# A change to a kernel

A Trainium2 kernel in raw Bass. Each change is traced through the code before it is run; then its result is given, and at the end why.

## The inputs

From the reference program:

~~~python
kernel_name = 'mk_adaln_d2_jaxref_r4_bd8e20'
~~~

The reference program's inputs, by name, type and shape:

~~~text
L0_attn_x: float32 [4, 1024, 256]
L0_attn_Wq: float32 [256, 256]
L0_attn_bq: float32 [256]
L0_attn_Wk: float32 [256, 256]
L0_attn_bk: float32 [256]
L0_attn_Wv: float32 [256, 256]
L0_attn_bv: float32 [256]
L0_attn_Wbeta: float32 [16, 256]
L0_attn_bbeta: float32 [16]
L0_attn_Wo: float32 [256, 256]
L0_attn_bo: float32 [256]
L0_attn_wq_conv: float32 [256, 4]
L0_attn_bq_conv: float32 [256]
L0_attn_wk_conv: float32 [256, 4]
L0_attn_bk_conv: float32 [256]
L0_attn_wv_conv: float32 [256, 4]
L0_attn_bv_conv: float32 [256]
L0_attn_norm_w: float32 [16]
L0_ffn_router_w: float32 [256, 16]
L0_ffn_wg_r: float32 [16, 256, 64]
L0_ffn_wu_r: float32 [16, 256, 64]
L0_ffn_wd_r: float32 [16, 64, 256]
L0_ffn_wg_s: float32 [2, 256, 128]
L0_ffn_wu_s: float32 [2, 256, 128]
L0_ffn_wd_s: float32 [2, 128, 256]
L0_c: float32 [4, 256]
L0_wmod: float32 [256, 1536]
L1_attn_W_in: float32 [256, 256]
L1_attn_b_in: float32 [256]
L1_attn_W_qkva: float32 [2048, 256]
L1_attn_b_qkva: float32 [2048]
L1_attn_W_y: float32 [256, 512]
L1_attn_b_y: float32 [256]
L1_attn_W_out: float32 [256, 256]
L1_attn_b_out: float32 [256]
L1_attn_h0_re: float32 [8, 32, 32]
L1_attn_h0_im: float32 [8, 32, 32]
L1_ffn_uzman_embeddings: float32 [8, 256]
L1_ffn_W1: float32 [8, 256, 1024]
L1_ffn_b1: float32 [8, 1024]
L1_ffn_W2: float32 [8, 1024, 256]
L1_ffn_b2: float32 [8, 256]
L1_ffn_onbellek_durumu: float32 [8]
L1_c: float32 [4, 256]
L1_wmod: float32 [256, 1536]
~~~

## The kernel

This version passes the check below. Parts that the changes do not touch are left out, as marked.

~~~python
import itertools
from contextlib import ExitStack
import numpy as np
import concourse.bass as bass
from concourse import mybir
F32 = mybir.dt.float32
I32 = mybir.dt.int32
U32 = mybir.dt.uint32
ALU = mybir.AluOpType
ACT = mybir.ActivationFunctionType
AX = mybir.AxisListType
P = 128
B, L, D = 4, 1024, 256
KC = D // P
SEG = 128
NSEG = L // SEG
# ... lines 17 to 21 left out
TILES0 = (E0 * MID0 + SHARED0) // P
SHARED_TILES = SHARED0 // P
ROUTED0 = TILES0 - SHARED_TILES
DOWN0 = [(0, 4), (4, 8), (8, 10)]
# ... lines 26 to 31 left out
BLK = 32
# ... lines 33 to 39 left out
UP0_AT, DOWN0_AT = 0, TILES0 // 2
V_AT = DOWN0_AT + len(DOWN0)
QKA_AT = V_AT + 1
Y_AT = QKA_AT + 3
EXPERT_AT = Y_AT + 1
EXPERT_LOADS = [(w, e, half) for e in range(E1) for w in range(2) for half in range(2)]
LOADS = EXPERT_AT + len(EXPERT_LOADS)
CH = 32
# ... lines 48 to 53 stand in the diff
COLS = {}
def column_layout():
    at = 0
# ... lines 57 to 63 left out
def const_layout():
    at = 0
    for name, n in (("ident", P), ("ones16", P), ("ones", P), ("head_of", HP), ("rev16", 16), ("rev8", 8),
# ... lines 67 to 73 left out
class Signal:
    def __init__(self, handle, rest, nxt, pre):
        self.handle, self.rest, self.nxt, self.pre, self.count = handle, rest, nxt, pre, 0
    def base(self, seg):
        return self.rest * max(seg, 0) + self.nxt * min(max(seg + 1, 0), NSEG) + self.pre * min(max(seg - PRE, 0), NSEG)
def build(nc, ins, out):
    with ExitStack() as ctx:
# ... lines 81 to 95 left out
        shift_scale = sb("shift_scale", [P, 2, 4, KC, B])
        gates = sb("gates", [P, 2, 2, B, D])
        emb_rnorm = sb("emb_rnorm", [P, E1])
        before = sb("before", [P, P])
# ... lines 100 to 121 left out
        ident = const("ident")
        sel = const("sel")[0:E0].rearrange("p (c j) -> p c j", c=ROUTED0)
        X = sb("X", [P, B, D])
        xn = sb("xn", [P, B, D])
        hT = sb("hT", [P, KC, B, SEG])
        ln_stats = sb("ln_stats", [P, B, 6])
        ln_mv = sb("ln_mv", [P, B, 2])
        ln_var = sb("ln_var", [P, B])
        ln_std = sb("ln_std", [P, B])
        ln_rstd = sb("ln_rstd", [P, B])
# ... lines 132 to 146 left out
        arena = sb("arena", [P, ARENA])
# ... lines 148 to 177 left out
        hid0, o = carve(o, [P, TILES0, B, SEG])
# ... lines 179 to 236 left out
        bank = [banks_[:, i, :] for i in range(8)]
        signals = []
        def signal(name, rest=0, nxt=0, pre=0):
            s = Signal(ctx.enter_context(nc.semaphore(name)), rest, nxt, pre)
            signals.append(s)
            return s
# ... lines 243 to 255 left out
        ring_in = [signal(f"ring_in{i}", rest=16 * len(range(i, EXPERT_AT, SLOTS))) for i in range(SLOTS)]
        h_out = signal("h_out", rest=16 * 2 * B)
        n_out = signal("n_out", nxt=16)
# ... lines 259 to 270 stand in the diff
        na_ok = signal("na_ok", nxt=16)
        sub_ok = signal("sub_ok", nxt=1)
# ... lines 273 to 281 left out
        hid0_ok = signal("hid0_ok", rest=10)
        res_taken = signal("res_taken")
        x_done = signal("x_done", rest=6)
# ... lines 285 to 294 left out
        rt_var = signal("rt_var", rest=1)
        rt_gap = signal("rt_gap", rest=1)
# ... lines 297 to 303 stand in the diff
        v_tok_mm = signal("v_tok_mm", pre=2)
        beta_mm = signal("beta_mm", pre=1)
# ... lines 306 to 309 left out
        wt_mm = signal("wt_mm", nxt=2)
        ws_mm = signal("ws_mm", nxt=8)
# ... lines 312 to 318 stand in the diff
        up_mm = signal("up_mm", rest=10)
        down0_used = signal("down0_used", rest=2)
# ... lines 321 to 330 left out
        act_step = signal("act_step")
        pre_root = signal("pre_root", pre=1)
# ... lines 333 to 340 stand in the diff
        par_ok = signal("par_ok", pre=4)
        k_tok_ok = signal("k_tok_ok", pre=2)
# ... lines 343 to 362 left out
        zeroed = signal("zeroed", rest=6)
# ... lines 364 to 383 left out
        def up(s, who=None):
            s.count += 1
            if who is not None:
                last[who] = s
            return s.handle, 1
# ... lines 389 to 414 left out
        def _(sp):
# ... lines 416 to 427 left out
            def turn(seg, rest, nxt, pre):
                def at(s, k):
                    return s.handle, s.base(seg) + k
                if seg == PRE:
                    sp.wait_ge(started.handle, 4)
                    sp.sem_inc(seg_open.handle, 1)
                def load_next():
                    sp.dma_start(X_next, x_seg[seg + 2:seg + 3].rearrange("a p b d -> (a p) b d")).then_inc(*up16(x_next_in))
                if pre and not rest:
                    if nxt:
                        sp.wait_ge(pre_tr.handle, pre_tr.base(seg - 1) + KC)
                    load_next()
                def load(n):
                    if n >= SLOTS:
                        was = n - SLOTS
                        if was < DOWN0_AT:
# ... lines 444 to 450 stand in the diff
                            free = at(plane_mm, 4 * (was - QKA_AT + 1))
                        else:
                            free = at(y3_mm, KC)
                        sp.wait_ge(*free)
                    sp.dma_start(ring[:, n % SLOTS, :], ins["w_ring"][n]).then_inc(*up16(ring_in[n % SLOTS]))
                if rest:
# ... lines 457 to 463 stand in the diff
                if nxt:
                    sp.wait_ge(*at(na_ok, 16))
# ... lines 466 to 475 left out
                if nxt:
                    sp.wait_ge(*at(sub_ok, 1))
# ... lines 478 to 487 left out
                if rest:
                    sp.wait_ge(*at(x_done, 6))
                    sp.dma_start(x_d[seg:seg + 1].rearrange("a p b d -> (a p) b d"), X[:, :, :]).then_inc(*up16(x_out))
                counted(seg, [x_in, x_next_in, x_out, n_out, n_in, u_out, u_in, *ring_in])
# ... lines 492 to 520 left out
            sp.wait_ge(h_out.handle, h_out.base(NSEG))
# ... lines 522 to 539 left out
            sp.wait_ge(x_out.handle, x_out.base(NSEG))
# ... lines 541 to 550 left out
        def _(act):
# ... lines 552 to 557 left out
            act.activation(emb_rnorm[:, :], bank[1][:, 0:E1], ACT.Sqrt).then_inc(emb_root.handle, 1)
            act.wait_ge(emb_root.handle, 1)
            act.sem_inc(started.handle, 1)
            def turn(seg, rest, nxt, pre):
                def at(s, k):
                    return s.handle, s.base(seg) + k
                def settle():
                    s = last[me]
                    act.wait_ge(s.handle, s.count)
                if seg == PRE:
                    act.wait_ge(seg_open.handle, 1)
                def norm_root(n):
                    act.wait_ge(*at(ln_var_ok, n + 1))
                    act.activation(ln_std[:, :], ln_var[:, :], ACT.Sqrt).then_inc(*up(ln_root, me))
                def norm_modulate(n, blk, which, base=0):
                    act.wait_ge(*at(ln_tr, n + 1))
                    for k in range(KC):
                        for b in range(B):
                            ins_ = act.activation(hT[:, k, b, :], bank[base + k][:, b * SEG:(b + 1) * SEG], ACT.Identity,
# ... lines 577 to 585 stand in the diff
                        for b in range(B):
                            ins_ = act.activation(hT_next[:, k, b, :], bank[2 + k][:, b * SEG:(b + 1) * SEG], ACT.Identity,
                                                  bias=shift_scale[:, 0, 0, k, b:b + 1],
                                                  scale=shift_scale[:, 0, 1, k, b:b + 1])
                    ins_.then_inc(*up(pre_hT, me))
                def take_projection(i, k):
# ... lines 592 to 595 left out
                    act.activation(PX[:, k, :, PAST:], bank[2 + k][:, :].rearrange("p (b t) -> p b t", b=B),
                                   ACT.Identity, bias=col("bqkv", n)).then_inc(*up(px_ok, me))
# ... lines 598 to 614 left out
                def key_root():
                    act.wait_ge(*at(nrm, 1))
                    act.activation(norms[:, 0].rearrange("p k b h -> p (k b h)"), bank[2][:, 0:KC * B * HC], ACT.Sqrt)\
                        .then_inc(*up(k_root, me))
                def query_root():
                    act.wait_ge(*at(nrm, 2))
                    act.activation(q_norm[:, :, :, :].rearrange("p k b h -> p (k b h)"), bank[3][:, 0:KC * B * HC], ACT.Sqrt)\
                        .then_inc(*up(q_root, me))
                def spread_queries():
                    for e in range(2):
                        for k in range(KC):
                            act.activation(EXP[:, 2 + e, k], Qc[:, k], ACT.Copy, scale=parity[:, e:e + 1])\
                                .then_inc(*up(par_ok, me))
                def take_scaled_keys(k):
                    act.wait_ge(*at(kpT_mm, k + 1))
                    act.activation(KpT[:, k].rearrange("p b t -> p (b t)"), bank[2 + k][:, :], ACT.Copy)
                    for e in range(2):
                        ins_ = act.activation(EXP[:, e, k].rearrange("p b t -> p (b t)"), bank[2 + k][:, :], ACT.Copy,
                                              scale=parity[:, e:e + 1])
# ... lines 634 to 638 left out
                if rest:
                    norm_root(0)
                if rest:
                    norm_modulate(0, 0, 2, 4)
                    act.wait_ge(*at(logit_sub, 1))
                    act.activation(lg[:, 1], lg[:, 0], ACT.Exp).then_inc(*up(exp_ok, me))
                    for i in range(TILES0):
                        act.wait_ge(*at(gate_mm, i + 1))
                        if i >= 2:
# ... lines 648 to 654 stand in the diff
                                       bias=col("b_in", k)).then_inc(*up(u_ok, me))
                    def mag_sqrt(hg):
                        act.wait_ge(*at(mag_ok, hg + 1))
                        act.activation(t2[:, 0], t1[:, 0], ACT.Sqrt).then_inc(*up(mag_root, me))
                    for hg in range(HG):
                        Q3, K2, TT = Q3s[hg], K2s[hg], TTs[hg]
                        for c in range(6):
# ... lines 662 to 665 left out
                            act.activation(dst, bank[n % 4][:, :], ACT.Identity, bias=col("b_qka", n))\
                                .then_inc(*up(plane_ok, me))
                            if c == 3:
                                act.wait_ge(*at(plane_ok, n + 1))
                                act.activation(Q3[:, 0], Q3[:, 2], ACT.Copy, scale=-1.0).then_inc(*up(q_neg, me))
# ... lines 671 to 673 left out
                    for b in range(B):
# ... lines 675 to 678 left out
                        act.activation(V3[:, b, :, 0, :], made[:, :, 1], ACT.Copy, scale=-1.0).then_inc(*up(v3_ok, me))
# ... lines 680 to 686 left out
                    def lay_near(hg):
                        act.wait_ge(*at(block_ok, 2 * (INNER - 1) + hg + 1))
                        for pair in range(2):
                            for n in range(NCH):
                                blk = slice(BLK * n, BLK * n + BLK)
                                ins_ = act.activation(score_pairs[hg][pair][blk, :, :, :, blk].rearrange("p h b r t -> p (h b r) t"),
                                                      nears[hg][blk, 2 * pair:2 * pair + 2].rearrange("p h b r t -> p (h b r) t"),
# ... lines 694 to 721 left out
                    def take_blocks(k, hg):
# ... lines 723 to 726 left out
                        for n in range(NCH):
                            blk = slice(BLK * n, BLK * n + BLK)
# ... lines 729 to 732 left out
                            elif k < INNER:
                                laid_ = raws[hg][blk].rearrange("p (h g t) -> p h g t", h=HP, t=half)
                            else:
                                laid_ = nears[hg][blk].rearrange("p h b r t -> p h (b r) t")[0:half, :, :, half:]
# ... lines 737 to 755 left out
                    if pre:
                        act.wait_ge(*at(pre_var, 1))
                        act.activation(ln_std[:, :], ln_var[:, :], ACT.Sqrt).then_inc(*up(pre_root, me))
# ... lines 759 to 765 left out
                    for k in range(KC):
                        act.wait_ge(*at(y3_mm, k + 1))
                        act.activation(y3T[:, k].rearrange("p b t -> p (b t)"), bank[k][:, :], ACT.Silu,
                                       bias=col("b_y", k)).then_inc(*up(y3_ok, me))
                elif pre:
                    act.wait_ge(*at(pre_var, 1))
                    act.activation(ln_std[:, :], ln_var[:, :], ACT.Sqrt).then_inc(*up(pre_root, me))
                    next_columns()
# ... lines 774 to 780 stand in the diff
                if nxt:
                    act.wait_ge(*at(tx_mm, 1))
                    for j in range(NCH):
                        act.activation(XX[:, :, j].rearrange("p x h e -> p h x e"),
# ... lines 785 to 791 stand in the diff
                if nxt:
                    for k in range(KC):
# ... lines 794 to 801 left out
                if rest:
                    act.wait_ge(*at(rt_var, 1))
                    act.activation(rs[:, 1], rs[:, 0], ACT.Sqrt).then_inc(*up(rt_root, me))
# ... lines 805 to 824 left out
                if nxt:
                    act.wait_ge(*at(o_var, 1))
                    act.activation(o_sum[:, 2], o_sum[:, 1], ACT.Sqrt).then_inc(*up(root, me))
# ... lines 828 to 842 left out
            for i in range(TILES1):
                for pair in range(HT1 // 2):
# ... lines 845 to 847 left out
                    for half in range(2):
                        t = 2 * pair + half
                        ins_ = act.activation(hid1[:, i % 2, t], bank[pair][:, half * T1:(half + 1) * T1], ACT.Gelu,
                                              bias=b1[:, i % 2, t:t + 1])
                    ins_.then_inc(*up(hid1_ok))
        @block.vector
        def _(dve):
# ... lines 855 to 893 left out
            for n in range(NCH):
                blk = slice(BLK * n, BLK * n + BLK)
# ... lines 896 to 914 left out
            def turn(seg, rest, nxt, pre):
                def at(s, k):
                    return s.handle, s.base(seg) + k
                def settle():
                    s = last[me]
                    dve.wait_ge(s.handle, s.count)
                def step(ins_):
                    ins_.then_inc(*up(dve_step, me))
                    settle()
                def norm_sums(rows_, ready):
                    if me in last:
                        settle()
                    for b in range(B):
                        ins_ = dve.bn_stats(ln_stats[:, b, :], rows_[:, b, :])
                    step(ins_)
                    for b in range(B):
                        ins_ = dve.bn_aggr(ln_mv[:, b, :], ln_stats[:, b, :])
                    step(ins_)
                    dve.tensor_scalar(ln_var[:, :], ln_mv[:, :, 1], 1e-5, None, ALU.add).then_inc(*up(ready, me))
                def norm_rows(rows_, out_, done):
                    step(dve.reciprocal(ln_rstd[:, :], ln_std[:, :]))
                    for b in range(B):
                        ins_ = dve.tensor_scalar(out_[:, b, :], rows_[:, b, :], ln_mv[:, b, 0:1], ln_rstd[:, b:b + 1],
                                                 ALU.subtract, ALU.mult)
                    ins_.then_inc(*up(done, me))
                def layer_norm(n):
                    norm_sums(X, ln_var_ok)
                    dve.wait_ge(*at(ln_root, n + 1))
                    norm_rows(X, xn, xn_ok)
# ... lines 944 to 946 left out
                    dve.wait_ge(*at(pre_root, 1))
                    norm_rows(X_next, X_next, pre_rows)
# ... lines 949 to 955 stand in the diff
                            step(dve.tensor_tensor(xn[:, two], y, g, ALU.mult))
                        else:
                            step(dve.tensor_tensor(xn[:, two], y, row(bias).unsqueeze(1).to_broadcast([P, 2, D]),
                                                   ALU.add))
                            step(dve.tensor_tensor(xn[:, two], xn[:, two], g, ALU.mult))
                        dve.tensor_tensor(X[:, two], X[:, two], xn[:, two], ALU.add).then_inc(*up(x_done, me))
                if seg == PRE:
# ... lines 963 to 965 left out
                def substitute(first, end):
                    for t in range(first, end):
                        for c in range(2):
                            part = sub_prod[:, c, 0:t * t].rearrange("p (j s) -> p j s", s=t)
                            dve.wait_ge(*at(sub_mul, 2 * (t - 1) + c + 1))
                            dve.tensor_reduce(Usub[:, c, 0:t, t], part, AX.X, ALU.add).then_inc(*up(sub_sum, me))
                    settle()
                def chunk_rows(c):
                    q = slice(CH * c, CH * c + CH)
                    for k in range(KC):
                        dve.wait_ge(*at(ws_mm, KC * c + k + 1))
                        dve.tensor_tensor(Zc[q, k].rearrange("p j (h e) -> p j h e", e=HD0),
                                          XX[q, 0, :, k * HC:(k + 1) * HC],
                                          bank[6 + k][q, :].rearrange("p (j h e) -> p j h e", j=NCH, e=HD0), ALU.subtract)\
# ... lines 980 to 986 left out
                def conv(i, first, end):
                    z = CONV_ORDER[i]
                    y = (Kc, Q_next, Vc)[z]
                    if first == 0:
# ... lines 991 to 995 left out
                    for tap in range(first, end):
                        out_ = Qc if z == 1 and tap == TAPS - 1 else y
                        for k in range(KC):
# ... lines 999 to 1003 left out
                            else:
                                dve.wait_ge(dve_step.handle, dve_step.count - 1)
                                ins_ = dve.scalar_tensor_tensor(out_[:, k], PX[:, k, :, tap:tap + SEG],
                                                                col("w_conv", 4 * n + tap), y[:, k], ALU.mult, ALU.add)
                            ins_.then_inc(*up(dve_step, me))
# ... lines 1009 to 1064 left out
                if rest:
                    dve.wait_ge(*at(ln_root, 1))
# ... lines 1067 to 1069 left out
                if rest:
                    def wide(v, n):
                        return v.unsqueeze(2).to_broadcast([P, B, n])
                    def pick(best, hot, scores, tie, rev, s1, s2, m):
# ... lines 1074 to 1082 left out
                        step(dve.tensor_reduce(m, s2, AX.X, ALU.max))
                        step(dve.tensor_tensor(hot, s2, wide(m, n), ALU.is_equal))
                    def hidden_tile(i):
                        h = hid0[:, i].rearrange("p b t -> p (b t)")
# ... lines 1087 to 1093 left out
                        ins_.then_inc(*up(hid0_ok, me))
                    dve.wait_ge(*at(router, 1))
                    logits = bank[2][:, 0:B * E0].rearrange("p (b e) -> p b e", b=B)
                    step(dve.tensor_reduce(sm[:, 0], logits, AX.X, ALU.max))
                    dve.tensor_tensor(lg[:, 0], logits, wide(sm[:, 0], E0), ALU.subtract).then_inc(*up(logit_sub, me))
                    dve.wait_ge(*at(exp_ok, 1))
                    step(dve.tensor_reduce(sm[:, 1], lg[:, 1], AX.X, ALU.add))
                    step(dve.reciprocal(sm[:, 2], sm[:, 1]))
# ... lines 1102 to 1111 left out
                    step(dve.reciprocal(sm[:, 7], sm[:, 6]))
# ... lines 1113 to 1118 left out
                    if nxt:
                        dve.wait_ge(*at(n_in, n_in.nxt))
                    for i in range(SHARED_TILES, TILES0):
# ... lines 1122 to 1131 stand in the diff
                    flat = "p r b t -> p r (b t)"
                    def twice(v):
                        return v.unsqueeze(1).to_broadcast([P, 2, v.shape[-1]])
# ... lines 1135 to 1158 left out
                    def state_step(hg):
                        total = level_table(hg, LEVELS)
                        dve.wait_ge(*at(r_mm, hg + 1))
                        settle()
# ... lines 1163 to 1200 left out
                    for lev, hg in itertools.product(range(LEVELS), range(HG)):
# ... lines 1202 to 1216 left out
                        dve.tensor_tensor(tmp(t1), q_hi, over(Tb[:, 0]), ALU.mult).then_inc(*up(dve_step, me))
                        dve.tensor_tensor(tmp(t2), q_lo, over(Tb[:, 1]), ALU.mult).then_inc(*up(dve_step, me))
                        dve.tensor_tensor(ta, w[:, :, :, 0], twice(w[:, 0, :, 1]), ALU.mult).then_inc(*up(dve_step, me))
                        step(dve.tensor_tensor(tb, w[:, :, :, 0], twice(w[:, 1, :, 1]), ALU.mult))
                        dve.tensor_tensor(wider[:, 0], ta[:, 0], tb[:, 1], ALU.subtract)
# ... lines 1222 to 1226 left out
                        dve.tensor_tensor(tmp(u1), kk, over(Ta[:, 0]), ALU.mult).then_inc(*up(dve_step, me))
                        dve.tensor_tensor(tmp(u2), kk, over(Ta[:, 1]), ALU.mult).then_inc(*up(dve_step, me))
                        settle()
# ... lines 1230 to 1232 left out
                        dve.tensor_tensor(kk[:, 0], tmp(u1)[:, 0], tmp(u2)[:, 1], ALU.subtract)
# ... lines 1234 to 1236 left out
                        settle()
                    if pre:
                        next_norm()
# ... lines 1240 to 1246 stand in the diff
                    substitute(1, CH)
                    dve.sem_inc(*up(sub_ok))
                elif pre:
                    next_norm()
# ... lines 1251 to 1257 stand in the diff
                if nxt:
                    chunk_rows(0)
                if pre:
# ... lines 1261 to 1288 left out
                if rest:
# ... lines 1290 to 1293 left out
                    step(dve.reciprocal(rs[:, 5], rs[:, 4]))
# ... lines 1295 to 1309 left out
                    dve.tensor_tensor(rs[:, 10], rs[:, 7], rs[:, 6], ALU.subtract).then_inc(*up(rt_gap, me))
# ... lines 1311 to 1347 left out
            def plan_step(ins_):
                planned[0] += 1
                ins_.then_inc(dve_step.handle, 1)
                dve.wait_ge(dve_step.handle, dve_step.base(NSEG) + planned[0])
# ... lines 1352 to 1354 left out
            count, tiles, end = plan[:, 1, 0:E1], plan[:, 1, E1:2 * E1], plan[:, 1, 2 * E1:3 * E1]
            wide = plan[:, 2]
            expert, first, dummy, local, safe, h_row = [nums[:, a] for a in range(6)]
# ... lines 1358 to 1389 left out
            moved, part = plan[:, 3, 0:NSEG * 2 * B], plan[:, 4, 0:NSEG * 2 * B]
# ... lines 1391 to 1410 left out
            for s in range(NSEG):
# ... lines 1412 to 1422 left out
                plan_step(dve.tensor_tensor(m, m, gates[:, 1, 1], ALU.mult))
# ... lines 1424 to 1426 left out
        def _(pool):
            me = "pool"
            pool.iota(apart, [[1, P]], base=0, channel_multiplier=-1).then_inc(numbered.handle, 1)
            pool.iota(counting, [[1, TILES1]], base=0, channel_multiplier=0).then_inc(numbered.handle, 1)
            for c in range(NCH):
                pool.wait_ge(numbered.handle, 2 + c)
                pool.iota(near[CH * c:CH * c + CH, :], [[1, CH]], base=0, channel_multiplier=-1).then_inc(numbered.handle, 1)
            pool.sem_inc(started.handle, 1)
            def turn(seg, rest, nxt, pre):
                def at(s, k):
                    return s.handle, s.base(seg) + k
                def settle():
                    s = last[me]
                    pool.wait_ge(s.handle, s.count)
                if nxt:
                    pool.wait_ge(*at(n_in, n_in.nxt))
                    for t in range(1, CH):
                        for c in range(2):
                            if t > 1:
                                pool.wait_ge(*at(sub_sum, 2 * (t - 2) + c + 1))
                            part = sub_prod[:, c, 0:t * t].rearrange("p (j s) -> p j s", s=t)
                            pool.tensor_tensor(part, Usub[:, c, 0:t, 0:t],
# ... lines 1449 to 1455 stand in the diff
                        pool.memset(near_score.rearrange("p h b r t -> p (h b r t)"), 0.0).then_inc(*up(zeroed, me))
                    pool.memset(score[:, :, :, :, :].rearrange("p h b r t -> p (h b r t)"), 0.0).then_inc(*up(zeroed, me))
# ... lines 1458 to 1461 left out
                    settle()
# ... lines 1463 to 1469 left out
                    pool.wait_ge(h_out.handle, h_out.base(seg + 1))
                else:
                    pool.wait_ge(seg_open.handle, 1)
                if me in last:
                    settle()
                counted(seg, [zeroed, sub_mul])
# ... lines 1476 to 1489 left out
        def _(pe):
            NTAB = 16 * (len(TABLES) + 6 + HG * B)
            mm = pe.matmul
# ... lines 1493 to 1495 left out
            for k in range(KC):
                i_ = mm(bank[1][:, 0:E1], const("ones"), esq[:, k], start=(k == 0), stop=(k == KC - 1))
            i_.then_inc(emb_sum.handle, 1)
            for blk in range(2):
                for w, src in enumerate((0, 1, 3, 4)):
                    for kc in range(KC):
                        at_ = ((blk * 4 + w) * KC + kc) * B
                        for k in range(KC):
                            i_ = mm(bank[0][:, at_:at_ + B], wmod[blk][:, k, src * D + kc * P:src * D + kc * P + P],
                                    silu_c[:, blk, k, :], start=(k == 0), stop=(k == KC - 1))
# ... lines 1506 to 1508 left out
            for i in range(8):
                blk, g = i // 4, (i // 2) % 2
                for j in range(2):
                    b = 2 * (i % 2) + j
                    for k in range(KC):
                        src = (2 + 3 * g) * D
                        i_ = mm(bank[i][:, j * D:(j + 1) * D], c_wide[:, blk, k, b], wmod[blk][:, k, src:src + D],
# ... lines 1516 to 1518 left out
            def turn(seg, rest, nxt, pre):
                def at(s, k):
                    return s.handle, s.base(seg) + k
                def rhs(t, k):
                    return t[:, k].rearrange("p b t -> p (b t)")
                def was(s, k):
                    return s.handle, s.base(seg - 1) + k
                def turn_rows(n, base=0):
                    pe.wait_ge(*at(xn_ok, n + 1))
                    for k in range(KC):
# ... lines 1529 to 1537 stand in the diff
                    return i_
                def tokens(banks, src, w, ready=None):
                    for j in range(2):
                        if j and ready is not None:
                            pe.wait_ge(*ready)
                        for i in range(2):
                            for k in range(KC):
                                i_ = mm(bank[banks[j]][:, i * D:(i + 1) * D], src[:, k, 2 * j + i, :], w[:, k, :],
                                        start=(k == 0), stop=(k == KC - 1))
                        i_.then_inc(*up(res))
                def next_rows():
                    pe.wait_ge(*at(pre_rows, 1))
                    for k in range(KC):
                        for b in range(B):
                            i_ = pe.transpose(bank[2 + k][:, b * SEG:(b + 1) * SEG], X_next[:, b, k * P:(k + 1) * P], ident)
# ... lines 1553 to 1562 left out
                def beta_logits():
                    pe.wait_ge(*at(px_ok, 1))
                    logits = bank[2][:, 0:KC * B * HC].rearrange("p (k b h) -> p b k h", k=KC, b=B)
                    for b in range(B):
                        mm(logits[:, b], bb_wide[:, :], ident[0:H0, 0:H0].rearrange("p (k h) -> p k h", k=KC),
                           start=True, stop=False)
                        for k in range(KC):
                            i_ = mm(logits[:, b], hT_next[:, k, b, :], w_beta[:, k, :].rearrange("p (k h) -> p k h", k=KC),
# ... lines 1571 to 1673 left out
                if nxt:
# ... lines 1675 to 1679 left out
                    if rest:
                        pe.wait_ge(*at(x_done, 2))
# ... lines 1682 to 1688 left out
                if rest:
                    if nxt:
                        pe.wait_ge(*at(na_ok, 8))
                    pe.wait_ge(*at(hT_ok, 1))
                    for b in range(B):
                        for k in range(KC):
                            i_ = mm(bank[2][:, b * E0:(b + 1) * E0], hT[:, k, b, :], w_router[:, k, :],
# ... lines 1696 to 1702 left out
                    def spread(i):
                        mm(bank[3 * (i % 2) + 2][:, :], sel[:, i - SHARED_TILES, :], combT[:, :, :].rearrange("e b t -> e (b t)"),
                           start=True, stop=True).then_inc(*up(up_mm))
                    def turn_weights(n, src, width):
                        for b in range(B):
                            i_ = pe.transpose(bank[6][0:width, b * SEG:(b + 1) * SEG], src[:, b, :], ident)
                        i_.then_inc(*up(comb_tr))
                    for i in range(TILES0):
# ... lines 1711 to 1718 left out
                        if i >= 2:
                            pe.wait_ge(*at(sg_ok, i - 1))
                            pe.wait_ge(*at(hid0_ok, i - 1))
                        c = slice((i % 2) * P, (i % 2 + 1) * P)
                        channels(bank[3 * (i % 2)][:, :], both[:, 0], c, hT).then_inc(*up(gate_mm))
                        i_ = channels(bank[3 * (i % 2) + 1][:, :], both[:, 1], c, hT)
                        if i < SHARED_TILES:
# ... lines 1726 to 1743 stand in the diff
                    for n in range(6 * HG):
                        if n >= 4:
                            pe.wait_ge(*at(plane_ok, n - 3))
# ... lines 1747 to 1749 left out
                    def value_columns(b):
                        w_v = slot(V_AT).rearrange("p (k c) -> p k c", k=KC)
                        mm(bank[4 + b][:, :], const("ones")[0:1, :], row("b_v")[0:1, :], start=True, stop=False)
                        for k in range(KC):
                            i_ = mm(bank[4 + b][:, :], uT[:, k, b, :], w_v[:, k, :], start=False, stop=(k == KC - 1))
# ... lines 1755 to 1882 left out
                if pre:
                    beta_logits()
# ... lines 1885 to 1898 stand in the diff
                               start=(k == 0), stop=(k == KC - 1))
                if nxt:
# ... lines 1901 to 1908 left out
                if rest:
                    pe.wait_ge(*at(hsq_ok, 1))
                    for b in range(B):
                        for k in range(KC):
                            i_ = mm(bank[0][:, 32 + b:33 + b], sqh[:, k, b, :], const("ones")[:, 0:1],
                                    start=(k == 0), stop=(k == KC - 1))
                    i_.then_inc(*up(router))
                def turn_tokens(j):
                    if j:
                        pe.wait_ge(*at(h_tok_ok, j))
                    for b in (2 * j, 2 * j + 1):
                        for k in range(KC):
                            i_ = pe.transpose(bank[1][:, (b % 2) * D + k * P:(b % 2) * D + (k + 1) * P], hT[:, k, b, :], ident)
# ... lines 1922 to 2100 left out
~~~

## The check

Each version is built for the chip and then run in the instruction-level simulator with its race detector on. The run must end, and the outputs must be finite and agree with the reference within bounds. A version can fail by a data race, a semaphore race, a deadlock, NaN or inf, wrong values, a read of memory that it has not written, or a refusal by the build. The simulator fills memory that was never written with NaN and refuses most reads of bytes that still belong to an earlier tile.

## Change 1, to the kernel above

~~~diff
--- before.py
+++ after.py
@@ -48,6 +48,8 @@
 ARENA = 22544
 NCH = SEG // CH
 SUB_STEPS = (1, 8, 13, 16, 18, 20, 22, 24, 28)
+DOWN_BANKS = (6, 7, 4, 5)
+EARLY = B - 1
 GRAM_BANKS = [(4, 5, 2, 3), (6, 7, 0, 1)]
 CONV_ORDER = (0, 2, 1)
 PRE = -2
@@ -259,12 +261,12 @@
         n_in = signal("n_in", nxt=32)
         u_out = signal("u_out", nxt=16)
         u_in = signal("u_in", nxt=64)
-        dve_step = signal("dve_step", rest=222, nxt=13, pre=36)
+        dve_step = signal("dve_step", rest=233, nxt=13, pre=36)
         pre_var = signal("pre_var", pre=1)
         pre_rows = signal("pre_rows", pre=1)
         rank_read = signal("rank_read", rest=1)
-        ln_var_ok = signal("ln_var_ok", rest=3)
-        xn_ok = signal("xn_ok", rest=3)
+        ln_var_ok = signal("ln_var_ok", rest=4)
+        xn_ok = signal("xn_ok", rest=4)
         px_free = signal("px_free", pre=6)
         conv_ok = signal("conv_ok", pre=3)
         kp_ok = signal("kp_ok", pre=2)
@@ -297,7 +299,7 @@
         hot_ok = signal("hot_ok", rest=1)
         pos_ok = signal("pos_ok", rest=1)
         h_tok_ok = signal("h_tok_ok", rest=2)
-        ln_tr = signal("ln_tr", rest=3)
+        ln_tr = signal("ln_tr", rest=4)
         pre_tr = signal("pre_tr", pre=2)
         proj = signal("proj", pre=6)
         k_tok_mm = signal("k_tok_mm", pre=2)
@@ -312,7 +314,7 @@
         su_mm = signal("su_mm", nxt=8)
         az_mm = signal("az_mm", nxt=1)
         ot_mm = signal("ot_mm", nxt=2)
-        res = signal("res", rest=6)
+        res = signal("res", rest=8)
         router = signal("router", rest=2)
         comb_tr = signal("comb_tr", rest=1)
         gate_mm = signal("gate_mm", rest=10)
@@ -333,8 +335,8 @@
         pre_hT = signal("pre_hT", pre=1)
         k_root = signal("k_root", pre=1)
         q_root = signal("q_root", pre=1)
-        ln_root = signal("ln_root", rest=3)
-        hT_ok = signal("hT_ok", rest=3)
+        ln_root = signal("ln_root", rest=4)
+        hT_ok = signal("hT_ok", rest=4)
         px_ok = signal("px_ok", pre=6)
         beta_ok = signal("beta_ok", pre=1)
         sq_ok = signal("sq_ok", pre=4)
@@ -444,7 +446,7 @@
                             free = at(up_mm, 2 * was + 2)
                         elif was < V_AT:
                             d = was - DOWN0_AT
-                            free = at(down0_used, d + 1) if d + 1 < len(DOWN0) else at(res, 4)
+                            free = at(down0_used, d + 1) if d + 1 < len(DOWN0) else at(res, 2 + B)
                         elif was < QKA_AT:
                             free = at(v_mm, B)
                         elif was < Y_AT:
@@ -457,7 +459,7 @@
                     here = x_seg[seg:seg + 1]
                     sp.wait_ge(x_out.handle, x_out.base(seg))
                     if seg > 0:
-                        sp.wait_ge(xn_ok.handle, xn_ok.base(seg - 1) + 3)
+                        sp.wait_ge(xn_ok.handle, xn_ok.base(seg - 1) + 4)
                     sp.dma_start(X[:, :, :], here.rearrange("a p b d -> (a p) b d")).then_inc(*up16(x_in))
                     for n in range(SLOTS):
                         load(n)
@@ -577,9 +579,6 @@
                                                   bias=shift_scale[:, blk, which, k, b:b + 1],
                                                   scale=shift_scale[:, blk, which + 1, k, b:b + 1])
                     ins_.then_inc(*up(hT_ok, me))
-                def layer_norm(n, blk, which):
-                    norm_root(n)
-                    norm_modulate(n, blk, which)
                 def next_columns():
                     act.wait_ge(*at(pre_tr, KC))
                     for k in range(KC):
@@ -648,7 +647,18 @@
                             act.wait_ge(*at(hid0_ok, i - 1))
                         act.activation(sg0[:, i % 2].rearrange("p b t -> p (b t)"), bank[3 * (i % 2)][:, :], ACT.Silu)\
                             .then_inc(*up(sg_ok, me))
-                    layer_norm(1, 1, 0)
+                    for part, (first, end) in enumerate(((0, EARLY), (EARLY, B))):
+                        act.wait_ge(*at(ln_var_ok, part + 2))
+                        act.activation(ln_std[:, first:end], ln_var[:, first:end], ACT.Sqrt).then_inc(*up(ln_root, me))
+                    for part, (first, end) in enumerate(((0, EARLY), (EARLY, B))):
+                        act.wait_ge(*at(ln_tr, part + 2))
+                        for k in range(KC):
+                            for b in range(first, end):
+                                ins_ = act.activation(hT[:, k, b, :],
+                                                      bank[2 * part + k][:, (b - first) * SEG:(b - first + 1) * SEG], ACT.Identity,
+                                                      bias=shift_scale[:, 1, 0, k, b:b + 1],
+                                                      scale=shift_scale[:, 1, 1, k, b:b + 1])
+                        ins_.then_inc(*up(hT_ok, me))
                     for k in range(KC):
                         act.wait_ge(*at(u_mm, k + 1))
                         act.activation(uT[:, k].rearrange("p b t -> p (b t)"), bank[2 + k][:, :], ACT.Silu,
@@ -774,7 +784,7 @@
                 if pre:
                     take_projection(0, 0)
                 if rest:
-                    norm_root(2)
+                    norm_root(3)
                 if pre:
                     take_projection(0, 1)
                     take_beta()
@@ -785,7 +795,7 @@
                                        bank[4 + j][:, :].rearrange("p (h x e) -> p h x e", h=H0, x=2), ACT.Copy)\
                             .then_inc(*up(xx_ok, me))
                 if rest:
-                    norm_modulate(2, 1, 2)
+                    norm_modulate(3, 1, 2)
                 if pre:
                     for k in range(KC):
                         take_projection(1, k)
@@ -949,7 +959,7 @@
                 def residual(n, banks, blk, which, bias):
                     for j in range(2):
                         two = slice(2 * j, 2 * j + 2)
-                        dve.wait_ge(*at(res, 2 * n + j + 1))
+                        dve.wait_ge(*at(res, (B + 2 if n else 0) + j + 1))
                         y = bank[banks[j]][:, :].rearrange("p (b d) -> p b d", b=2)
                         g = gates[:, blk, which, two]
                         if bias is None:
@@ -1122,10 +1132,37 @@
                         hidden_tile(i)
                         if nxt and i + 1 < TILES0:
                             substitute(*SUB_STEPS[i - SHARED_TILES:i - SHARED_TILES + 2])
+                    def down_residual(b):
+                        dve.wait_ge(*at(res, 2 + b + 1))
+                        step(dve.tensor_tensor(xn[:, b], bank[DOWN_BANKS[b]][:, 0:D], gates[:, 0, 1, b], ALU.mult))
+                        ins_ = dve.tensor_tensor(X[:, b], X[:, b], xn[:, b], ALU.add)
+                        if b % 2:
+                            ins_.then_inc(*up(x_done, me))
+                            settle()
+                        else:
+                            step(ins_)
+                        step(dve.bn_stats(ln_stats[:, b, :], X[:, b, :]))
+                        step(dve.bn_aggr(ln_mv[:, b, :], ln_stats[:, b, :]))
+                    def down_norm(first, end, part):
+                        dve.tensor_scalar(ln_var[:, first:end], ln_mv[:, first:end, 1], 1e-5, None, ALU.add)\
+                            .then_inc(*up(ln_var_ok, me))
+                        dve.wait_ge(*at(ln_root, part + 2))
+                        step(dve.reciprocal(ln_rstd[:, first:end], ln_std[:, first:end]))
+                        for b in range(first, end):
+                            ins_ = dve.tensor_scalar(xn[:, b, :], X[:, b, :], ln_mv[:, b, 0:1], ln_rstd[:, b:b + 1],
+                                                     ALU.subtract, ALU.mult)
+                        ins_.then_inc(*up(xn_ok, me))
+                    middle = (SUB_STEPS[-2] + SUB_STEPS[-1]) // 2
                     if nxt:
-                        substitute(*SUB_STEPS[-2:])
-                    residual(1, (6, 7), 0, 1, None)
-                    layer_norm(1)
+                        substitute(SUB_STEPS[-2], middle)
+                    down_residual(0)
+                    if nxt:
+                        substitute(middle, SUB_STEPS[-1])
+                    for b in range(1, EARLY):
+                        down_residual(b)
+                    down_norm(0, EARLY, 0)
+                    down_residual(EARLY)
+                    down_norm(EARLY, B, 1)
                     if nxt:
                         substitute(SUB_STEPS[-1], CH)
                         dve.sem_inc(*up(sub_ok))
@@ -1240,7 +1277,7 @@
                     for hg in range(HG):
                         state_step(hg)
                     residual(2, (0, 1), 1, 0, "b_out")
-                    layer_norm(2)
+                    layer_norm(3)
                 elif nxt:
                     next_norm()
                     dve.wait_ge(*at(n_in, n_in.nxt))
@@ -1251,7 +1288,7 @@
                 if pre:
                     conv(0, 0, TAPS)
                 if rest:
-                    dve.wait_ge(*at(hT_ok, 3))
+                    dve.wait_ge(*at(hT_ok, 4))
                     dve.tensor_tensor(sqh[:, :, :, :], hT[:, :, :, :], hT[:, :, :, :], ALU.mult).then_inc(*up(hsq_ok, me))
                 if pre:
                     conv(1, 0, 2)
@@ -1449,7 +1486,7 @@
                                                Nsub[:, c, t, 0:t].unsqueeze(1).to_broadcast([P, t, t]), ALU.mult)\
                                 .then_inc(*up(sub_mul, me))
                 if rest:
-                    pool.wait_ge(*(at(sub_ok, 1) if nxt else at(ln_var_ok, 2)))
+                    pool.wait_ge(*(at(sub_ok, 1) if nxt else at(ln_var_ok, 3)))
                     pool.memset(nears[0].rearrange("p h b r t -> p (h b r t)"), 0.0).then_inc(*up(zeroed, me))
                     pool.memset(Hx[:, :, :, :, :].rearrange("p b r h j -> p (b r h j)"), 0.0).then_inc(*up(zeroed, me))
                     for near_score in nears[1:]:
@@ -1529,9 +1566,6 @@
                         for b in range(B):
                             i_ = pe.transpose(bank[base + k][:, b * SEG:(b + 1) * SEG], xn[:, b, k * P:(k + 1) * P], ident)
                     i_.then_inc(*up(ln_tr))
-                def layer_norm(n):
-                    turn_rows(n)
-                    pe.wait_ge(*at(hT_ok, n + 1))
                 def channels(dst, w, cols_, src, n=KC):
                     for k in range(n):
                         i_ = mm(dst, w[:, k, cols_], rhs(src, k), start=(k == 0), stop=(k == n - 1))
@@ -1726,18 +1760,25 @@
                             i_.then_inc(*up(up_mm))
                         elif i >= SHARED_TILES + 2:
                             spread(i)
-                    pe.wait_ge(*at(hid0_ok, TILES0))
                     downs = [slot(DOWN0_AT + d).rearrange("p (t c) -> p t c", c=D) for d in range(len(DOWN0))]
                     for b in range(B):
                         for d, (first, end) in enumerate(DOWN0):
                             for i in range(first, end):
-                                i_ = mm(bank[6 + b // 2][:, (b % 2) * D:(b % 2 + 1) * D], hid0[:, i, b, :],
+                                if b == 0:
+                                    pe.wait_ge(*at(hid0_ok, i + 1))
+                                i_ = mm(bank[DOWN_BANKS[b]][:, 0:D], hid0[:, i, b, :],
                                         downs[d][:, i - first, :], start=(i == 0), stop=(i == TILES0 - 1))
                             if b == B - 1 and d + 1 < len(DOWN0):
                                 i_.then_inc(*up(down0_used))
-                        if b % 2:
-                            i_.then_inc(*up(res))
-                    layer_norm(1)
+                        i_.then_inc(*up(res))
+                    for part, (first, end) in enumerate(((0, EARLY), (EARLY, B))):
+                        pe.wait_ge(*at(xn_ok, part + 2))
+                        for k in range(KC):
+                            for b in range(first, end):
+                                i_ = pe.transpose(bank[2 * part + k][:, (b - first) * SEG:(b - first + 1) * SEG],
+                                                  xn[:, b, k * P:(k + 1) * P], ident)
+                        i_.then_inc(*up(ln_tr))
+                    pe.wait_ge(*at(hT_ok, 3))
                     for k in range(KC):
                         channels(bank[2 + k][:, :], w_in, slice(k * P, (k + 1) * P), hT).then_inc(*up(u_mm))
                     pe.wait_ge(*at(u_ok, KC))
@@ -1885,14 +1926,14 @@
                 if nxt:
                     delta_rows(range(3 * quarter, H0)).then_inc(*up(tx_mm))
                 if rest:
-                    turn_rows(2)
+                    turn_rows(3)
                 if pre:
                     for k in range(KC):
                         project(1, k)
                 if nxt:
                     delta_weights()
                 if rest:
-                    pe.wait_ge(*at(hT_ok, 3))
+                    pe.wait_ge(*at(hT_ok, 4))
                     for b in range(B):
                         for k in range(KC):
                             mm(bank[0][:, b * E1:(b + 1) * E1], hT[:, k, b, :], w_emb[:, k, :],
~~~

### Trace

1. The diff, in order.
   - New constants: `DOWN_BANKS = (6, 7, 4, 5)` and `EARLY = B - 1` = 3.
   - Signal rests: `dve_step` 222 to 233; `ln_var_ok`, `xn_ok`, `ln_tr`, `ln_root`, `hT_ok` 3 to 4; `res` 6 to 8.
   - SP: the last down ring slot is freed at `res` 6; the X load waits for `xn_ok` 4.
   - ACT: the middle norm becomes two parts (b 0..2 and b 3) reading banks 0,1 then 2,3; the last norm is numbered 3; the helper `layer_norm` goes.
   - DVE: `residual(1)` and `layer_norm(1)` become `down_residual(b)` and `down_norm`; `substitute` 24..28 is split at 26; the last norm is 3.
   - Pool: waits for `ln_var_ok` 3 when there is no next segment.
   - PE: down products go one bank per b, with one `res` each and a per-tile `hid0_ok` wait for b 0; transposes come in two parts; `hT_ok` waits are 3, then 4.

2. `dve_step` is summed. Removed: `residual(1)` with bias None has one `step` per j, so 2, and `layer_norm(1)` has stats, aggr and reciprocal, so 3; total 5. Added: `down_residual` for even b has mult, add, stats, aggr = 4; for odd b the add goes to `x_done`, leaving 3. The sum over b is 4+3+4+3 = 14. `down_norm` adds one reciprocal twice, so 16. Net +11, and 222 + 11 = 233. It agrees.

3. `res`: the first residual waits for 1 and 2. Down products raise it to 3, 4, 5, 6, and `dve.wait_ge(*at(res, 2 + b + 1))` waits for exactly those. `residual(2)` waits for `B + 2 + j + 1` = 7, 8, and `tokens` increments twice. The total 8 matches. `x_done`: 2 + (b=1, b=3) + 2 = 6, unchanged.

4. Norm signals. `ln_var_ok`: 1 from norm 0, 2 and 3 from `down_norm`, 4 from `layer_norm(3)`, whose `norm_sums` increments once. `ln_root`: ACT waits `part + 2` of `ln_var_ok` and raises 2, 3; DVE waits `part + 2`. `xn_ok` 2, 3 are met by PE with `part + 2`; `ln_tr` 2, 3 by ACT; `hT_ok` 2, 3. PE then waits for `hT_ok` 3 before `u_mm`. The last norm uses `n + 1` = 4 everywhere: `norm_root(3)`, `turn_rows(3)`, `norm_modulate(3, 1, 2)`, DVE's `hT_ok` 4 and PE's `hT_ok` 4. All rests are 4. Each increment stands at part level, after the k and b loops, so it fires once per part.

5. Can the split deadlock? ACT takes both roots before the first modulate, so it holds at `ln_var_ok` 3. That needs `down_residual(3)`, hence `res` 6. PE issues all four b before its first `xn_ok` wait, so `res` 6 needs `hid0_ok` 10, but not `xn_ok` 2 or 3. DVE in `down_norm(0, 3, 0)` waits for `ln_root` 2, which ACT raises after `ln_var_ok` 2, before waiting for 3. The split `substitute` depends only on `sub_mul`, and pool depends only on `sub_sum`; the ranges 24..26 and 26..28 keep the order of t. No cycle appears.

6. The `hid0_ok` wait moved inside the b 0 loop. Trip i=0 waits for 1, i=5 for 6, i=9 for 10. Tiles are made in order i, and the last instruction of `hidden_tile(i)` increments. After b 0, all ten are done, so b 1..3 need no wait. Does bank 6 get overwritten too early? Its earlier tenant in this stretch is `turn_weights`. PE at i=9 has waited for `hid0_ok` 8; routed tiles up to there were spread from `combT`, the copy of that transpose. The exact copy line is left out, but the routed tiles depend on it. The earlier start of bank 6 therefore closes.

7. Banks 4 and 5 for b 2 and 3. Gate and up tiles with odd i use banks 3, 4, 5; the last is i=9, read by ACT and `hidden_tile(9)`. PE reaches b 2 only after `hid0_ok` 10, so the reads of 4 and 5 have completed. After the down products, DVE reads bank 6 while PE writes 7, 4 or 5: different banks, so the Trainium skill's PSUM page on collisions per bank and quadrant is met. The next writes to 4..7 are `value_columns`, after `hT_ok` 3, hence after `xn_ok` 3 and DVE's settled bank 5 read.

8. Transposes. Part 0 writes `bank[0]` and `bank[1]`, columns 0..383; their last readers belong to tile 8, finished by `hid0_ok` 10. Part 1 writes banks 2 and 3, columns 0..127; tiles 8 and 9 are finished as well. ACT reads 0,1 while PE may write 2,3: disjoint. Does `u_mm` into `bank[2 + k]` meet ACT's part 1 read? `pe.wait_ge(*at(hT_ok, 3))` precedes it. Planes later use banks 0,1, and that same wait covers part 0.

9. SBUF on DVE. `xn[:, b]` gets the product and is settled, then read by the add into `X[:, b]`, settled through `step` or through `x_done` plus `settle()`. Then stats, settled; aggr, settled. The skill's VectorE page says DRAIN does not protect a same-engine read after write; every such pair here has its wait. `down_norm(0, 3, 0)` leaves its writes to `xn[:, 0:3]` unsettled while `down_residual(3)` runs, but that touches only `xn[:, 3]`, `X[:, 3]`, `ln_stats[:, 3]` and `ln_mv[:, 3]`. PE's part 0 reads are of b 0..2 also. `ln_var` in `down_norm` is not settled, yet its reader is ACT through `ln_var_ok`, and DVE returns only through `ln_root`. `ln_std[:, 3:4]` written by ACT does not overlap DVE's reciprocal of `[:, 0:3]`. The later whole-row `norm_sums` begins with `settle()`.

10. `hT` is rewritten by ACT in part 0: its gate and up readers finished, since all hidden tiles did. Values: shift `[:, 1, 0]` and scale `[:, 1, 1]` equal the old `(1, 1, 0)` arguments; source column `(b - first) * SEG` matches the transpose. Gate `gates[:, 0, 1, b]` matches the old `(0, 1)`. Operands: one PSUM input per DVE instruction, fp32, matching `[P, D]` shapes; `ln_var[:, 3:4]` is `[P, 1]`.

11. Ring and pool. Down slots 0 and 1 are freed by `down0_used`, still raised at b 3; slot 2 at `res` 6, the end of b 3. Pool's memsets could touch bytes of `hid0` in the arena, whose layout is left out. Without a next segment, `ln_var_ok` 3 follows `res` 6, so the PE reads are over; 2 would have followed only `res` 5. With a next segment, `sub_ok` comes after `down_norm(EARLY, B, 1)`. Both close. SP's X reload at `xn_ok` 4 is the last norm.

12. Removed helpers: the printed calls of PE's and ACT's `layer_norm` are replaced. Any wait on the renumbered signals in left-out lines cannot be judged, though every printed one is updated.

13. Weighed: no fault is found; every count closes. The riskiest new access is the down product of b 2 into bank 4 after the bulk wait went; `pe.wait_ge(*at(hid0_ok, i + 1))` at i=9 closes it. The pool memset is next, closed by `ln_var_ok` 3. The forecast is a pass.

Verdict before the run: it passes the check (chance of passing: 90 in 100).

### Result

The version passed the check. It also gave the right result on a Trainium2 chip.

## Why change 1 passed

A near version failed with a data race:

~~~text
RaceCondition: Single-core race (core 0)
WRITE(arena) without proper synchronization with prior op READ(arena) which is PE instruction #15945, but this WRITE is only synchronized with PE instructions through #15936.
Prior Instruction I-34001 :  PE Matmult out=[dt.float32@banks_set+2560:[[4096, 128], [1, 256]]] in=[dt.float32@ring_set+2048:[[5120, 128], [1, 256]], dt.float32@arena_set+4480:[[22544, 128], [1, 128]]] start_tensor_calc=False stop_tensor_calc=False tile_size=(128, 128) tile_position=(0, 0) 
Current Instruction I-16320 :  PL Memset out=[dt.float32@arena_set+4096:[[22544, 128], [1, 1024]]] mode=Const constant=0  update:S[zeroed]++1
~~~

From that version to this one:

~~~diff
--- before.py
+++ after.py
@@ -1487,5 +1487,5 @@
                                 .then_inc(*up(sub_mul, me))
                 if rest:
-                    pool.wait_ge(*(at(sub_ok, 1) if nxt else at(ln_var_ok, 2)))
+                    pool.wait_ge(*(at(sub_ok, 1) if nxt else at(ln_var_ok, 3)))
                     pool.memset(nears[0].rearrange("p h b r t -> p (h b r t)"), 0.0).then_inc(*up(zeroed, me))
                     pool.memset(Hx[:, :, :, :, :].rearrange("p b r h j -> p (b r h j)"), 0.0).then_inc(*up(zeroed, me))
~~~

The weak point is Pool's first wait in the segment that has no next one. Before the change, `ln_var_ok` 2 followed the whole down product. Now `down_norm(0, EARLY, 0)` raises it after `res` 5, with PE possibly still on b 3. The line that holds is `at(ln_var_ok, 3)`: `down_norm(EARLY, B, 1)` raises it after `down_residual(3)` has waited for `res` 6, whose increment sits on PE's last product of b 3.

The near version differs only in waiting for 2, and its message fits in every number. The output at `banks_set+2560` is bank 5, b 3 in `DOWN_BANKS`. `ring_set+2048` fits the third down slot. If `hid0` starts at the arena's beginning (likely), `arena_set+4480` is tile 8, b 3: 8·512 + 3·128. The ordered limit #15936 is then the end of b 2, and #15945 is the ninth product of b 3. The memset covers 4096 to 5119, so it hits that tile.

The rule comes from the message: a write must be ordered after the prior read. The code shows which count gives that order. Where a next segment exists, `sub_ok` is raised after the second `down_norm`, so that branch was already safe.

The trace in hindsight. The forecast was right. Step 11 decided it: "2 would have followed only `res` 5" is exactly the near version's race, and `ln_var_ok` 3 follows `res` 6. The recount agrees elsewhere: `dve_step` +11 to 233, `res` 8, `x_done` 6, norm signals 4. Step 13 ranked bank 4 above the memset; the near run shows the memset wait to be a proven race point. Steps 6, 11 and 12 leaned in part on left-out lines: the copy out of bank 6, the arena layout, and unprinted waits on renumbered signals. The pass in the simulator raised no fault there, and the separate chip run gave the right result.

To carry over. When a norm or product is split into parts that each raise a signal, recheck every other engine's wait on the old count, above all one guarding a memset of aliased bytes: it must name the part that follows the last read.
